# A change to a kernel

A Trainium2 kernel in Tile. Each change is traced through the code before it is run; then its result is given, and at the end why.

## The inputs

From the reference program:

~~~python
kernel_name = 'mk_gps_d2_gnn_r16_9b443a'
~~~

The reference program's inputs, by name, type and shape:

~~~text
x: float32 [625, 1024]
src: int32 [10000]
dst: int32 [10000]
L0_gnn_rms_w: float32 [1024]
L0_gnn_W_down: float32 [1024, 256]
L0_gnn_Wl: float32 [256, 256]
L0_gnn_Wr: float32 [256, 256]
L0_gnn_att: float32 [4, 64]
L0_gnn_W_up: float32 [256, 1024]
L0_mix_W_q: float32 [1024, 1024]
L0_mix_b_q: float32 [1024]
L0_mix_W_k: float32 [1024, 1024]
L0_mix_b_k: float32 [1024]
L0_mix_W_v: float32 [1024, 1024]
L0_mix_b_v: float32 [1024]
L0_mix_W_o: float32 [1024, 1024]
L0_mix_b_o: float32 [1024]
L0_ffn_w_gate: float32 [256, 1024]
L0_ffn_w_up: float32 [256, 1024]
L0_ffn_w_down: float32 [1024, 256]
L1_gnn_W_self0: float32 [1024, 1024]
L1_gnn_W_neigh0: float32 [1024, 1024]
L1_gnn_b0: float32 [1024]
L1_gnn_W_self1: float32 [1024, 1024]
L1_gnn_W_neigh1: float32 [1024, 1024]
L1_gnn_b1: float32 [1024]
L1_mix_Wq: float32 [1024, 1024]
L1_mix_bq: float32 [1024]
L1_mix_Wk: float32 [1024, 1024]
L1_mix_bk: float32 [1024]
L1_mix_Wv: float32 [1024, 1024]
L1_mix_bv: float32 [1024]
L1_mix_Wo: float32 [1024, 1024]
L1_mix_bo: float32 [1024]
L1_ffn_g1: float32 [1024]
L1_ffn_g2: float32 [1024]
L1_ffn_Wq: float32 [1024, 1024]
L1_ffn_Wkc: float32 [256, 1024]
L1_ffn_Wvc: float32 [256, 1024]
L1_ffn_Wo: float32 [1024, 1024]
L1_ffn_Wr: float32 [8, 1024]
L1_ffn_expert_bias: float32 [8]
L1_ffn_sW1: float32 [1024, 1024]
L1_ffn_sW2: float32 [1024, 1024]
L1_ffn_sW3: float32 [1024, 1024]
L1_ffn_eW1: float32 [8, 1024, 1024]
L1_ffn_eW2: float32 [8, 1024, 1024]
L1_ffn_eW3: float32 [8, 1024, 1024]
~~~

## The kernel

This version passes the check below. Parts that the changes do not touch are left out, as marked.

~~~python
from contextlib import ExitStack
import concourse.bass as bass
import concourse.tile as tile
from concourse import mybir
from concourse.masks import make_identity
from concourse._compat import with_exitstack
FP = mybir.dt.float32
BF = mybir.dt.bfloat16
HF = mybir.dt.float16
I32 = mybir.dt.int32
AF = mybir.ActivationFunctionType
ALU = mybir.AluOpType
AX = mybir.AxisListType
PSUM = bass.MemoryType.PSUM
DRAM = bass.MemoryType.DRAM
N = 625
NT = 5
P = 125
NP = 626
HN = 313
E = 10000
ET = E // P
EN = -(-E // 128)
EF = E // 128
ER = E - EF * 128
D = 1024
KC = D // 128
NE = 8
NB = 17
# ... lines 30 to 32 left out
BIG = 1.5 * 2.0**35
@with_exitstack
def gps_kernel(ctx: ExitStack, tc: tile.TileContext, w: dict, out: bass.AP):
    nc = tc.nc
    const = ctx.enter_context(tc.tile_pool(name="const", bufs=1))
    dram = ctx.enter_context(tc.tile_pool(name="dram", bufs=1, space=DRAM))
    psums = []
    def ps1(name):
        pool, n = psums[-1]
        return pool.tile([128, 512], FP, tag="ps1", name=name, bufs=n)
    def ps2(name):
        return psums[-1][0].tile([128, 2, 512], FP, tag="ps2", name=name, bufs=3)
    ident = const.tile([128, 128], FP, name="ident")
    make_identity(nc, ident)
    eps_ln = const.tile([128, 1], FP, name="eps_ln")
    nc.vector.memset(eps_ln, 1e-5)
    eps_6 = const.tile([128, 1], FP, name="eps_6")
    nc.vector.memset(eps_6, 1e-6)
    blockmask = const.tile([128, 128], FP, name="blockmask")
# ... lines 52 to 55 left out
    def copy(dst, src):
        turn[0] ^= 1
        if turn[0]:
            nc.vector.tensor_copy(dst, src)
        else:
            nc.scalar.activation(dst, src, AF.Copy)
    def rows(pool, src, lo, n, tag, bufs=2):
        t = pool.tile([128, n], FP, tag=tag, name=tag, bufs=bufs)
        nc.sync.dma_start(out=t, in_=src[:, lo:lo + n].to_broadcast([128, n]))
        return t
    class Half:
        def __init__(self, pool, src, c):
            v = src.rearrange("(k p) n -> p k n", p=128)
            self.parts = []
            for i in range(2):
                t = pool.tile([128, 4, 512], FP, tag="w", name="w")
                nc.sync.dma_start(out=t, in_=v[:, 4 * i:4 * i + 4, c * 512:(c + 1) * 512])
                self.parts.append(t)
        def __call__(self, k, lo=0, n=512):
            return self.parts[k // 4][:, k % 4, lo:lo + n]
    def group(dst, pairs):
        for i, (lhsT, rhs) in enumerate(pairs):
            nc.tensor.matmul(dst, lhsT=lhsT, rhs=rhs, start=(i == 0), stop=(i == len(pairs) - 1))
    def feat(name, pairs):
        p = ps2(name)
        for h in range(2):
            group(p[:, h, :HN], [(a, b[:, h * HN:(h + 1) * HN]) for a, b in pairs])
        return p[:, :, :HN]
    def halves(ap):
        return ap.rearrange("p (h n) -> p h n", h=2)
    def nodes(t):
        return slice(t * P, (t + 1) * P)
    def pad(T):
        nc.vector.memset(T[:, :, N:NP], 0.0)
    def transpose_in(T, t, src, finish=None):
        for h in range(2):
            p = ps1("ptr").rearrange("p (c n) -> p c n", c=4)
            for c in range(4):
                k = 4 * h + c
                nc.tensor.transpose(p[:, c, :P], src[:, k * 128:(k + 1) * 128], ident[:P, :P])
            dst = T[:, 4 * h:4 * h + 4, nodes(t)]
            if finish is None:
                copy(dst, p[:, :, :P])
            else:
                finish(dst, p[:, :, :P], h)
    def rows_dma(eng, dst, src):
        eng.dma_start(out=dst[0:112], in_=src[0:112])
        eng.dma_start(out=dst[112:P], in_=src[112:P])
    def norm_stats(pool):
        mv = pool.tile([P, NT, 2], FP, name="mv")
        rstd = pool.tile([P, NT], FP, name="rstd")
        for t in range(NT):
            src = x[:, t, :]
            st = pool.tile([P, 2, 6], FP, tag="st", name="st", bufs=2)
            for h in range(2):
                nc.vector.bn_stats(st[:, h, :], src[:, h * 512:(h + 1) * 512])
            nc.vector.bn_aggr(mv[:, t, :], st)
        nc.scalar.activation(rstd, mv[:, :, 1], AF.Sqrt, bias=eps_ln[:P], scale=1.0)
        nc.vector.reciprocal(rstd, rstd)
        return mv, rstd
    def normed(dst, t, stats):
        mv, rstd = stats
        nc.vector.tensor_scalar(dst, x[:, t, :], mv[:, t, 0:1], rstd[:, t:t + 1],
                                op0=ALU.subtract, op1=ALU.mult)
    def rms(dst, src, scratch):
        nc.scalar.activation(scratch, src, AF.Square, accum_out=dst)
        nc.scalar.activation(dst, dst, AF.Sqrt, bias=eps_6[:P], scale=1.0 / D)
        nc.vector.reciprocal(dst, dst)
    def keys_values(pool, wpool, mid, xnT, c, Wk, bk, Wv, bv, bufs=2):
        wk, wv = Half(wpool, Wk, c), Half(wpool, Wv, c)
        bk_t = rows(pool, bk, c * 512, 512, "bk_t", bufs=1)
        bv_t = rows(pool, bv, c * 512, 512, "bv_t", bufs=1)
        kf = mid([P, NT, 512], "kf")
        v = mid([P, NT, 4, 129], "v")
        nc.vector.memset(v[:, :, :, 128:129], 1.0)
        for t in range(NT):
            pk = ps1("pk")
            group(pk[:P], [(xnT[:, k, nodes(t)], wk(k)) for k in range(KC)])
            kb = pool.tile([P, 512], FP, tag="kb", name="kb", bufs=bufs)
            nc.vector.tensor_tensor(kb, pk[:P], bk_t[:P], op=ALU.add)
            ke = pool.tile([P, 512], FP, tag="ke", name="ke", bufs=bufs)
            nc.scalar.activation(ke, kb, AF.Exp)
            nc.scalar.activation(kb, kb, AF.Relu)
            nc.vector.scalar_tensor_tensor(kf[:, t, :], ke, 1.0, kb, op0=ALU.min, op1=ALU.add)
            pv = ps1("pv")
            group(pv[:P], [(xnT[:, k, nodes(t)], wv(k)) for k in range(KC)])
            nc.vector.tensor_tensor(v[:, t, :, 0:128],
                                    pv[:P].rearrange("p (a b) -> p a b", a=4),
                                    bv_t[:P].rearrange("p (a b) -> p a b", a=4), op=ALU.add)
        kv = pool.tile([128, 4, 256], FP, tag="kv", name="kv", bufs=2)
        for a in range(4):
            pkv = ps1("pkv")
            group(pkv[:, :129], [(kf[:, t, a * 128:(a + 1) * 128], v[:, t, a, :])
                                 for t in range(NT)])
            nc.vector.tensor_tensor(kv[:, a, 0:128], pkv[:, 0:128], blockmask, op=ALU.mult)
            ks = pool.tile([128, 1], FP, tag="ks", name="ks", bufs=2)
            nc.vector.tensor_copy(ks, pkv[:, 128:129])
            nc.vector.tensor_scalar(kv[:, a, 128:256], blockmask, ks, None, op0=ALU.mult)
        return kv
    def queries(pool, wpool, xnT, oT, c, kv, Wq, bq_t, bufs=2):
        wq = Half(wpool, Wq, c)
        for a in range(4):
            m = 4 * c + a
            pq = feat("pq", [(wq(k, a * 128, 128), xnT[:, k, :]) for k in range(KC)])
            qe = pool.tile([128, NP], FP, tag="qe", name="qe", bufs=bufs)
            nc.scalar.activation(halves(qe), pq, AF.Exp, bias=bq_t[:, m:m + 1])
            qf = pool.tile([128, NP], FP, tag="qf", name="qf", bufs=bufs)
            nc.scalar.activation(halves(qf), pq, AF.Relu, bias=bq_t[:, m:m + 1])
            nc.vector.scalar_tensor_tensor(qf, qe, 1.0, qf, op0=ALU.min, op1=ALU.add)
            pd = feat("pd", [(kv[:, a, 128:256], qf)])
            z = pool.tile([128, NP], FP, tag="qe", name="z", bufs=bufs)
            nc.vector.tensor_scalar(halves(z), pd, 1e-6, None, op0=ALU.add)
            nc.vector.reciprocal(z, z)
            po = feat("po", [(kv[:, a, 0:128], qf)])
            nc.vector.tensor_tensor(halves(oT[:, m, :]), po, halves(z), op=ALU.mult)
    def linear_attention(pool, wpool, mid, xnT, oT, Wq, bq, Wk, bk, Wv, bv):
        bq_t = pool.tile([128, KC], FP, name="bq_t")
        nc.sync.dma_start(out=bq_t, in_=bq)
        for c in range(2):
            kv = keys_values(pool, wpool, mid, xnT, c, Wk, bk, Wv, bv)
            queries(pool, wpool, xnT, oT, c, kv, Wq, bq_t)
    graph = ctx.enter_context(ExitStack())
# ... lines 178 to 399 stand in the diff
        nc.sync.dma_start(out=wgu[:, :, 0:256], in_=w["w_gate"].rearrange("(k p) n -> p k n", p=128))
        nc.sync.dma_start(out=wgu[:, :, 256:512], in_=w["w_up"].rearrange("(k p) n -> p k n", p=128))
        wdn = pool.tile([128, 2, D], FP, name="wdn")
        nc.sync.dma_start(out=wdn, in_=w["w_down"].rearrange("(k p) n -> p k n", p=128))
        part = pool.tile([128, 3], FP, name="part")
        views = [wgu[:, :, 0:256], wgu[:, :, 256:512], wdn]
        for i, v in enumerate(views):
            nc.vector.tensor_reduce(part[:, i:i + 1], v, AX.XY, ALU.add, apply_absolute_value=True)
        mean1 = pool.tile([128, 128], FP, name="mean1")
        nc.vector.memset(mean1, 1.0 / (256 * D))
        pm = ps1("pm")
        group(pm[:, 0:3], [(mean1, part)])
        wmean = pool.tile([128, 3], FP, name="wmean")
        nc.vector.tensor_scalar(wmean, pm[:, 0:3], 1e-5, None, op0=ALU.max)
        wscale = pool.tile([128, 3], FP, name="wscale")
        nc.vector.reciprocal(wscale, wmean)
        for i, v in enumerate(views):
            nc.vector.tensor_scalar(v, v, wscale[:, i:i + 1], 1.0, op0=ALU.mult, op1=ALU.min)
            nc.vector.tensor_scalar(v, v, -1.0, MAGIC, op0=ALU.max, op1=ALU.add)
            nc.vector.tensor_scalar(v, v, MAGIC, None, op0=ALU.subtract)
        def quantise(dst, src, r, tag):
            nc.vector.tensor_reduce(r, src, AX.X, ALU.max, apply_absolute_value=True)
            nc.vector.tensor_scalar(r, r, 1e-5, None, op0=ALU.max)
            s = pool.tile([P, 1], FP, tag=tag, name=tag, bufs=2)
            nc.vector.reciprocal(s, r)
            nc.vector.tensor_scalar(s, s, 127.0, None, op0=ALU.mult)
            nc.vector.tensor_scalar(r, r, 1.0 / 127.0, None, op0=ALU.mult)
            nc.vector.tensor_scalar(dst, src, s, 127.0, op0=ALU.mult, op1=ALU.min)
            nc.vector.tensor_scalar(dst, dst, -128.0, MAGIC, op0=ALU.max, op1=ALU.add)
        def unmagic(dst, src, h=0):
            nc.vector.tensor_scalar(dst, src, MAGIC, None, op0=ALU.subtract)
        stats = norm_stats(pool)
        qT = pool.tile([128, KC, N], FP, name="qT")
        rx = pool.tile([P, NT], FP, name="rx")
        rh = pool.tile([P, NT], FP, name="rh")
        for t in range(NT):
            xn = pool.tile([P, D], FP, tag="xn", name="xn", bufs=2)
            normed(xn, t, stats)
            quantise(xn, xn, rx[:, t:t + 1], "sx")
            transpose_in(qT, t, xn, unmagic)
        for t in range(NT):
            pgu = ps1("pgu")
            group(pgu[:P], [(qT[:, k, nodes(t)], wgu[:, k, :]) for k in range(KC)])
# ... lines 443 to 445 left out
            nc.scalar.activation(sg, pgu[:P, 0:256], AF.Sigmoid, scale=rgu[:, 0:1])
# ... lines 447 to 449 left out
            pt = ps1("phT").rearrange("p (c n) -> p c n", c=4)
            for c in range(2):
                nc.tensor.transpose(pt[:, c, :P], sg[:, c * 128:(c + 1) * 128], ident[:P, :P])
            hT = pool.tile([128, 2, P], FP, tag="hT", name="hT", bufs=2)
            unmagic(hT, pt[:, 0:2, :P])
            rd = pool.tile([P, 1], FP, tag="rd", name="rd", bufs=2)
            nc.vector.tensor_scalar(rd, wmean[:P, 2:3], rh[:, t:t + 1], None, op0=ALU.mult)
            for c in range(2):
                pp = ps1("pdn")
                group(pp[:P], [(hT[:, k, :], wdn[:, k, c * 512:(c + 1) * 512]) for k in range(2)])
                xc = x[:, t, c * 512:(c + 1) * 512]
                nc.vector.scalar_tensor_tensor(xc, pp[:P], rd, xc, op0=ALU.mult, op1=ALU.add)
    with ExitStack() as st2:
        pool = st2.enter_context(tc.tile_pool(name="l1", bufs=1))
        wpool = st2.enter_context(tc.tile_pool(name="l1w", bufs=4))
        big = st2.enter_context(tc.tile_pool(name="l1b", bufs=4))
        midp = st2.enter_context(tc.tile_pool(name="l1m", bufs=2))
        def mid(shape, name):
            return midp.tile(shape, FP, tag="mid", name=name)
        def bigT(name):
            return big.tile([128, KC, NP], FP, tag="big", name=name)
        ones = pool.tile([P, P], FP, name="ones")
        nc.vector.memset(ones, 1.0)
        for t in range(NT):
            nc.vector.tensor_tensor(CT[:, t, nodes(t)], CT[:, t, nodes(t)], ident[:P, :P], op=ALU.subtract)
        pdeg = ps2("pdeg")
        for h in range(2):
            group(pdeg[:P, h, :HN], [(ones, CT[:, s, h * HN:(h + 1) * HN]) for s in range(NT)])
        dinv = pool.tile([P, NP], FP, name="dinv")
        nc.vector.tensor_scalar(halves(dinv), pdeg[:P, :, :HN], 1.0, None, op0=ALU.max)
        nc.vector.reciprocal(dinv, dinv)
        for s in range(NT):
            nc.vector.tensor_tensor(CT[:, s, :], CT[:, s, :], dinv, op=ALU.mult)
# ... lines 483 to 485 left out
        xn = big.tile([P, NT, D], FP, tag="big", name="xn", padded_shape=[P, NT, D])
        xnT = bigT("xnT")
# ... lines 488 to 503 left out
        z = big.tile([P, NT, D], FP, tag="big", name="z")
# ... lines 505 to 510 left out
        oT = bigT("oT")
        linear_attention(pool, wpool, mid, xnT, oT, w["L1_Wq"], w["L1_bq"], w["L1_Wk"], w["L1_bk"],
                         w["L1_Wv"], w["L1_bv"])
        for c in range(2):
            b1_t = rows(pool, w["b1"], c * 512, 512, "b1_t", bufs=1)
            bo_t = rows(pool, w["L1_bo"], c * 512, 512, "bo_t", bufs=1)
            nc.vector.tensor_tensor(b1_t, b1_t, bo_t, op=ALU.add)
            ws, wo = Half(wpool, w["W_self1"], c), Half(wpool, w["L1_Wo"], c)
            for t in range(NT):
                xc = x[:, t, c * 512:(c + 1) * 512]
                nc.gpsimd.tensor_tensor(xc, xc, b1_t[:P], op=ALU.add)
                pp = ps1("px3")
# ... lines 523 to 527 left out
    wpool = ctx.enter_context(tc.tile_pool(name="moew", bufs=7))
# ... lines 529 to 538 left out
        nc.vector.tensor_tensor(dst, src, g, op=ALU.mult)
    attn = ctx.enter_context(ExitStack())
    pool = attn.enter_context(tc.tile_pool(name="moe", bufs=1))
    big = attn.enter_context(tc.tile_pool(name="moeb", bufs=3))
    def bigT(name):
        return big.tile([128, KC, NP], FP, tag="big", name=name)
# ... lines 545 to 555 left out
    X = big.tile([P, NT, D], FP, tag="big", name="X")
# ... lines 557 to 568 left out
        pk = feat("pkc", [(wkc[:, k, a * 128:(a + 1) * 128], nxT[:, k, :]) for k in range(KC)])
        copy(halves(kcT[:, a, :]), pk)
    for t in range(NT):
        pv = ps1("pvc")
# ... lines 573 to 576 left out
        wq = Half(wpool, w["Wq"], c)
# ... lines 578 to 583 left out
            pT = pool.tile([P, NT, NP], FP, tag="pT", name="pT", bufs=1)
# ... lines 585 to 593 left out
                den = pool.tile([P, 1], FP, tag="den", name="den", bufs=2)
# ... lines 595 to 605 left out
        wo = Half(wpool, w["Wo"], c)
# ... lines 607 to 628 left out
        pl = ps1("plg")
# ... lines 630 to 643 left out
    nc.gpsimd.iota(num, pattern=[[0, NT], [1, NE]], base=-99, channel_multiplier=0,
                   allow_small_or_imprecise_dtypes=True)
# ... lines 646 to 665 left out
    before = pool.tile([P, P], FP, name="before")
# ... lines 667 to 698 left out
    nc.vector.tensor_tensor(rank, rank, first_blk.unsqueeze(1).to_broadcast([P, NT, NE]), op=ALU.add)
# ... lines 700 to 710 left out
    nc.vector.scalar_tensor_tensor(at_s, at_p, float(NB), at_b, op0=ALU.mult, op1=ALU.add)
    token = pool.tile([P, NT], I32, name="token")
    nc.gpsimd.iota(token, pattern=[[P, NT]], base=0, channel_multiplier=1)
# ... lines 714 to 725 left out
    nc.gpsimd.iota(blk, pattern=[[1, NB], [0, NE]], base=0, channel_multiplier=0,
                   allow_small_or_imprecise_dtypes=True)
# ... lines 728 to 733 left out
    count = nc.values_load(meta[0:1, NB:NB + 1], min_val=0, max_val=NB,
                           skip_runtime_bounds_check_because="a sum of eight clamped counts of blocks")
# ... lines 736 to 774 left out
        py = ps2("pyb")
# ... lines 776 to 877 left out
~~~

## The check

Each version is built for the chip and then run in the instruction-level simulator with its race detector on. The run must end, and the outputs must be finite and agree with the reference within bounds. A version can fail by a data race, a semaphore race, a deadlock, NaN or inf, wrong values, a read of memory that it has not written, or a refusal by the build. The simulator fills memory that was never written with NaN and refuses most reads of bytes that still belong to an earlier tile. Tile gives a tile its slot at its first write; tiles of one tag take their slots in the order in which the code first writes them, while other ready work may be reordered; a deadlock over slots is found when the kernel is built.

## Change 1, to the kernel above

~~~diff
--- before.py
+++ after.py
@@ -178,222 +178,457 @@
     gpool = graph.enter_context(tc.tile_pool(name="graph", bufs=1))
     CT = gpool.tile([P, NT, NP], FP, name="CT")
     xrows = w["x"].rearrange("(t p) d -> t p d", p=P)
+    class Stream:
+        def __init__(self):
+            self.open = []
+        def __call__(self, prep=None, pe=None, after=None, after2=None):
+            if prep is not None:
+                prep()
+            for steps in self.open:
+                if steps:
+                    steps.pop(0)()
+            self.open = [steps for steps in self.open if steps]
+            if pe is not None:
+                pe()
+            self.open.append([f for f in (after, after2) if f is not None])
+        def flush(self):
+            while self.open:
+                self()
+                self.open = [steps for steps in self.open if steps]
     with ExitStack() as st0:
+        st0.enter_context(tc.manual_schedule(engines={
+            mybir.EngineType.PE, mybir.EngineType.DVE, mybir.EngineType.Activation,
+            mybir.EngineType.Pool, mybir.EngineType.SP}))
         main = st0.enter_context(tc.tile_pool(name="l0", bufs=1))
         wpool = st0.enter_context(tc.tile_pool(name="l0w", bufs=6))
         big = st0.enter_context(tc.tile_pool(name="l0b", bufs=2))
         midp = st0.enter_context(tc.tile_pool(name="l0m", bufs=4))
+        do = Stream()
         def mid(shape, name):
             return midp.tile(shape, FP, tag="mid", name=name)
         goT = main.tile([128, 2, N], FP, name="goT")
         xl1 = main.tile([P, NT, 4, 65], FP, name="xl1")
-        kvs = []
         bq_t = main.tile([128, KC], FP, name="bq_t")
         scores = dram.tile([128 * 3080, 4], FP, name="scores")
         sview = scores[0:N * N, :].rearrange("(t p s) h -> t p (s h)", t=NT, p=P)
-        xnT = big.tile([128, KC, NP], FP, tag="big", name="xnT")
+        xnT = big.tile([128, KC, NP], FP, tag="big", name="xnT", padded_shape=[128, KC, 640])
         with ExitStack() as edges:
             pool = edges.enter_context(tc.tile_pool(name="l0e", bufs=1))
-            psA = edges.enter_context(tc.tile_pool(name="psA", bufs=1, space=PSUM))
-            psums.append((psA, 3))
-            xin = []
-            for i in range(3):
-                xi = mid([P, 2, D], "xin")
-                for j in range(2 if i < 2 else 1):
-                    rows_dma(nc.sync, xi[:, j, :], xrows[2 * i + j])
-                    xin.append(xi[:, j, :])
+            psA = edges.enter_context(ExitStack())
+            psums.append((psA.enter_context(tc.tile_pool(name="psA", bufs=1, space=PSUM)), 3))
+            xin = big.tile([P, NT, D], FP, tag="big", name="xin")
+            rows_dma(nc.sync, xin[:, 0, :], xrows[0])
             si = pool.tile([128, EN], I32, name="si")
             di = pool.tile([128, EN], I32, name="di")
             for dst, name in ((si, "src"), (di, "dst")):
                 flat = w[name].rearrange("a b -> (a b)")
                 nc.scalar.dma_start(out=dst[:, 0:EF], in_=flat[0:128 * EF].rearrange("(p t) -> p t", t=EF))
                 nc.scalar.dma_start(out=dst[0:ER, EF:EN], in_=flat[128 * EF:E].rearrange("(p t) -> p t", t=1))
+            rw = pool.tile([128, KC], FP, name="rw")
+            nc.scalar.dma_start(out=rw, in_=w["rms_w"])
             wd = wpool.tile([128, KC, 256], FP, tag="w", name="wd")
             nc.sync.dma_start(out=wd, in_=w["W_down"].rearrange("(k p) n -> p k n", p=128))
-            rw = pool.tile([128, KC], FP, name="rw")
-            nc.scalar.dma_start(out=rw, in_=w["rms_w"])
+            for t in range(1, NT):
+                rows_dma(nc.sync, xin[:, t, :], xrows[t])
             wlr = wpool.tile([128, 2, 512], FP, tag="w", name="wlr")
             nc.sync.dma_start(out=wlr[:, :, 0:256], in_=w["gat_Wl"].rearrange("(k p) n -> p k n", p=128))
             nc.sync.dma_start(out=wlr[:, :, 256:512], in_=w["gat_Wr"].rearrange("(k p) n -> p k n", p=128))
             att = pool.tile([128, 256], FP, name="att")
             nc.scalar.dma_start(out=att, in_=w["att"].to_broadcast([128, 256]))
             nc.scalar.dma_start(out=bq_t, in_=w["L0_bq"])
+            places = pool.tile([128, NP], HF, name="places")
+            nc.gpsimd.iota(places, pattern=[[1, NP]], base=0, channel_multiplier=0,
+                           allow_small_or_imprecise_dtypes=True)
             far = pool.tile([128, 440], FP, name="far")
             nc.gpsimd.memset(far, FAR)
-            nc.sync.dma_start(out=scores.rearrange("(p a b) h -> p a (b h)", p=128, a=28),
-                              in_=far.unsqueeze(1).to_broadcast([128, 28, 440]))
+            sf = pool.tile([128, EN], FP, name="sf")
+            df = pool.tile([128, EN], FP, name="df")
+            for dst, src in ((sf, si), (df, di)):
+                nc.vector.memset(dst[:, EF:EN], -1.0)
+                nc.vector.tensor_copy(dst[:, 0:EF], src[:, 0:EF])
+                nc.vector.tensor_copy(dst[0:ER, EF:EN], src[0:ER, EF:EN])
+            up = pool.tile([128, EN], FP, name="up")
+            nc.vector.tensor_scalar(up, df, float(HN), None, op0=ALU.is_ge)
+            dm = pool.tile([128, EN], FP, name="dm")
+            nc.vector.scalar_tensor_tensor(dm, up, -float(HN), df, op0=ALU.mult, op1=ALU.add)
+            nc.vector.tensor_scalar(up, up, 4095.0, 1.0, op0=ALU.mult, op1=ALU.add)
+            at = pool.tile([128, EN], I32, name="at")
+            nc.vector.scalar_tensor_tensor(at, df, float(N), sf, op0=ALU.mult, op1=ALU.add)
             pad(xnT)
-            nc.vector.tensor_tensor(wd, wd, rw.unsqueeze(2).to_broadcast([128, KC, 256]), op=ALU.mult)
             nc.vector.memset(xl1[:, :, :, 64:65], 1.0)
+            rwb = rw.unsqueeze(2).to_broadcast([128, KC, 256])
+            counting = iter([(lo, hi, t) for lo, hi in ((0, 27), (27, 53), (53, EN)) for t in range(lo, hi)])
+            part = {}
+            def count():
+                lo, hi, t = next(counting, (0, 0, 0))
+                if not hi:
+                    return False
+                def prep():
+                    od = pool.tile([128, HN + 1], BF, tag="od", name="od", bufs=3)
+                    nc.vector.tensor_scalar(od, places[:, 0:HN + 1], dm[:, t:t + 1], up[:, t:t + 1],
+                                            op0=ALU.is_equal, op1=ALU.mult)
+                    os = pool.tile([128, NP], BF, tag="os", name="os", bufs=3)
+                    nc.vector.tensor_scalar(os, places, sf[:, t:t + 1], None, op0=ALU.is_equal)
+                    part["od"], part["os"] = od, os
+                def pe():
+                    if t == lo:
+                        part["pc"] = psums[-1][0].tile([128, NT, 512], FP, tag="pct", name="pct", bufs=1)
+                    for j in range(NT):
+                        nc.tensor.matmul(part["pc"][:P, j, :HN], lhsT=part["os"][:, nodes(j)],
+                                         rhs=part["od"][:, :HN], start=(t == lo), stop=(t == hi - 1))
+                def decode():
+                    for j in range(0, NT, 2):
+                        js = slice(j, min(j + 2, NT))
+                        n = js.stop - j
+                        low, high, v = CT[:, js, 0:HN], CT[:, js, HN:NP], part["pc"][:P, js, :HN]
+                        u = pool.tile([P, 2, HN], FP, tag="u", name="u", bufs=1)[:, 0:n, :]
+                        nc.vector.tensor_scalar(u, v, 1728.0, BIG, op0=ALU.subtract, op1=ALU.add)
+                        nc.vector.tensor_scalar(u, u, BIG, None, op0=ALU.subtract)
+                        if lo == 0:
+                            nc.vector.tensor_tensor(low, v, u, op=ALU.subtract)
+                            nc.vector.tensor_scalar(high, u, 1.0 / 4096, None, op0=ALU.mult)
+                        else:
+                            nc.vector.scalar_tensor_tensor(high, u, 1.0 / 4096, high, op0=ALU.mult, op1=ALU.add)
+                            nc.vector.tensor_tensor(u, v, u, op=ALU.subtract)
+                            nc.vector.tensor_tensor(low, low, u, op=ALU.add)
+                    if hi == EN:
+                        for s in range(NT):
+                            nc.vector.tensor_tensor(CT[:, s, nodes(s)], CT[:, s, nodes(s)], ident[:P, :P],
+                                                    op=ALU.add)
+                do(prep, pe, decode if t == hi - 1 else None)
+                return True
             xlr = mid([P, NT, 512], "xlr")
             xl_d = dram.tile([N, 256], FP, name="xl_d")
             xr_d = dram.tile([N, 256], FP, name="xr_d")
             mv = pool.tile([P, NT, 2], FP, name="mv")
             rstd = pool.tile([P, NT], FP, name="rstd")
             r0 = pool.tile([P, NT], FP, name="r0")
-            for t in range(NT):
+            hold = {}
+            def norm(t):
                 st = pool.tile([P, 2, 6], FP, tag="st", name="st", bufs=2)
                 for h in range(2):
-                    nc.vector.bn_stats(st[:, h, :], xin[t][:, h * 512:(h + 1) * 512])
+                    nc.vector.bn_stats(st[:, h, :], xin[:, t, h * 512:(h + 1) * 512])
                 nc.vector.bn_aggr(mv[:, t, :], st)
-                rs, var, rr = rstd[:, t:t + 1], mv[:, t, 1:2], r0[:, t:t + 1]
-                nc.scalar.activation(rs, var, AF.Sqrt, bias=eps_ln[:P], scale=1.0)
+                rs = rstd[:, t:t + 1]
+                nc.scalar.activation(rs, mv[:, t, 1:2], AF.Sqrt, bias=eps_ln[:P], scale=1.0)
                 nc.vector.reciprocal(rs, rs)
-                xn = pool.tile([P, D], FP, tag="xn", name="xn", bufs=1)
-                nc.vector.tensor_scalar(xn, xin[t], mv[:, t, 0:1], rs, op0=ALU.subtract, op1=ALU.mult)
-                transpose_in(xnT, t, xn)
-                nc.vector.scalar_tensor_tensor(rr, var, rs, rs, op0=ALU.mult, op1=ALU.mult)
-                nc.scalar.activation(rr, rr, AF.Sqrt, bias=eps_6[:P], scale=1.0)
-                nc.vector.reciprocal(rr, rr)
-                pd = ps1("pxd")
-                group(pd[:P, :256], [(xnT[:, k, nodes(t)], wd[:, k, :]) for k in range(KC)])
-                xd = pool.tile([P, 256], FP, tag="xd", name="xd", bufs=2)
-                nc.vector.tensor_scalar(xd, pd[:P, :256], rr, None, op0=ALU.mult)
-                pt = ps1("pxdT").rearrange("p (c n) -> p c n", c=4)
-                for c in range(2):
-                    nc.tensor.transpose(pt[:, c, :P], xd[:, c * 128:(c + 1) * 128], ident[:P, :P])
-                xdT = pool.tile([128, 2, P], FP, tag="xdT", name="xdT", bufs=2)
-                copy(xdT, pt[:, 0:2, :P])
-                pl = ps1("plr")
-                group(pl[:P], [(xdT[:, k, :], wlr[:, k, :]) for k in range(2)])
-                nc.scalar.activation(xlr[:, t, :], pl[:P], AF.Copy)
-                rows_dma(nc.scalar, xl_d.rearrange("(t p) e -> t p e", p=P)[t], xlr[:, t, 0:256])
-                rows_dma(nc.scalar, xr_d.rearrange("(t p) e -> t p e", p=P)[t], xlr[:, t, 256:512])
-                nc.vector.tensor_copy(xl1[:, t, :, 0:64],
-                                      xlr[:, t, 0:256].rearrange("p (h e) -> p h e", h=4))
-            sf = pool.tile([128, EN], FP, name="sf")
-            df = pool.tile([128, EN], FP, name="df")
-            for dst, src in ((sf, si), (df, di)):
-                nc.vector.memset(dst[:, EF:EN], -1.0)
-                nc.vector.tensor_copy(dst[:, 0:EF], src[:, 0:EF])
-                nc.vector.tensor_copy(dst[0:ER, EF:EN], src[0:ER, EF:EN])
-            at = pool.tile([128, EN], I32, name="at")
-            nc.vector.scalar_tensor_tensor(at, df, float(N), sf, op0=ALU.mult, op1=ALU.add)
+                nc.vector.tensor_scalar(xin[:, t, :], xin[:, t, :], mv[:, t, 0:1], rs,
+                                        op0=ALU.subtract, op1=ALU.mult)
+            def turn_x(t):
+                do(None, lambda: transpose_in(xnT, t, xin[:, t, :]))
+            def down(t):
+                def prep():
+                    rr, rs = r0[:, t:t + 1], rstd[:, t:t + 1]
+                    nc.vector.scalar_tensor_tensor(rr, mv[:, t, 1:2], rs, rs, op0=ALU.mult, op1=ALU.mult)
+                    nc.scalar.activation(rr, rr, AF.Sqrt, bias=eps_6[:P], scale=1.0)
+                    nc.vector.reciprocal(rr, rr)
+                def pe():
+                    hold["pd"] = ps1("pxd")
+                    group(hold["pd"][:P, :256], [(xnT[:, k, nodes(t)], wd[:, k, :]) for k in range(KC)])
+                def after():
+                    hold["xd"] = pool.tile([P, 256], FP, tag="xd", name="xd", bufs=2)
+                    nc.vector.tensor_scalar(hold["xd"], hold["pd"][:P, :256], r0[:, t:t + 1], None, op0=ALU.mult)
+                do(prep, pe, after)
+            def turn_down(t):
+                def pe():
+                    hold["pt"] = ps1("pxdT").rearrange("p (c n) -> p c n", c=4)
+                    for c in range(2):
+                        nc.tensor.transpose(hold["pt"][:, c, :P], hold["xd"][:, c * 128:(c + 1) * 128],
+                                            ident[:P, :P])
+                def after():
+                    hold["xdT"] = pool.tile([128, 2, P], FP, tag="xdT", name="xdT", bufs=2)
+                    nc.vector.tensor_copy(hold["xdT"], hold["pt"][:, 0:2, :P])
+                do(None, pe, after)
+            def left_right(t):
+                def pe():
+                    hold["pl"] = ps1("plr")
+                    group(hold["pl"][:P], [(hold["xdT"][:, k, :], wlr[:, k, :]) for k in range(2)])
+                def after():
+                    nc.scalar.activation(xlr[:, t, :], hold["pl"][:P], AF.Copy)
+                    rows_dma(nc.scalar, xl_d.rearrange("(t p) e -> t p e", p=P)[t], xlr[:, t, 0:256])
+                    rows_dma(nc.scalar, xr_d.rearrange("(t p) e -> t p e", p=P)[t], xlr[:, t, 256:512])
+                do(None, pe, after)
+            for _ in range(4):
+                count()
+            nc.vector.tensor_tensor(wd, wd, rwb, op=ALU.mult)
+            norm(0)
+            for t in range(NT):
+                turn_x(t)
+                count()
+                if t + 1 < NT:
+                    norm(t + 1)
+                down(t)
+                count()
+                turn_down(t)
+                count()
+                left_right(t)
+            do.flush()
+            nc.sync.dma_start(out=scores.rearrange("(p a b) h -> p a (b h)", p=128, a=28),
+                              in_=far.unsqueeze(1).to_broadcast([128, 28, 440]))
             def score(dst, m, n, p):
                 nc.vector.scalar_tensor_tensor(m, m, 0.2, m, op0=ALU.mult, op1=ALU.max)
                 nc.vector.tensor_tensor(m, m, att[0:p].unsqueeze(1).to_broadcast([p, n, 256]), op=ALU.mult)
                 nc.vector.tensor_reduce(dst, m.rearrange("p t (h e) -> p t h e", h=4), AX.X, ALU.add)
             es = pool.tile([128, EN, 4], FP, name="es")
-            G = 3
-            for lo in list(range(0, EF, G)) + [EF]:
-                p, n = (128, min(G, EF - lo)) if lo < EF else (ER, 1)
-                a = pool.tile([128, G, 256], FP, tag="ga", name="ga", bufs=2)
-                b = pool.tile([128, G, 256], FP, tag="gb", name="gb", bufs=2)
-                for j in range(n):
-                    for dst, src, ix in ((a, xl_d, si), (b, xr_d, di)):
+            G = 2
+            groups = [(lo, min(G, EF - lo), 128) for lo in range(0, EF, G)] + [(EF, 1, ER)]
+            ab = {}
+            def gather(g, j):
+                lo, n, p = groups[g]
+                if j == 0:
+                    ab[g] = [pool.tile([128, G, 256], FP, tag=k, name=k, bufs=3) for k in ("ga", "gb")]
+                if j < n:
+                    for dst, src, ix in ((ab[g][0], xl_d, si), (ab[g][1], xr_d, di)):
                         nc.gpsimd.indirect_dma_start(
                             out=dst[0:p, j, :], out_offset=None, in_=src[:, :],
                             in_offset=bass.IndirectOffsetOnAxis(ap=ix[0:p, lo + j:lo + j + 1], axis=0))
+            def score_group(g):
+                lo, n, p = groups[g]
+                a, b = ab.pop(g)
                 m = a[0:p, 0:n, :]
                 nc.vector.tensor_tensor(m, m, b[0:p, 0:n, :], op=ALU.add)
                 score(es[0:p, lo:lo + n, :], m, n, p)
-                for j in range(lo, lo + n):
+            def scatter(g, j):
+                lo, n, p = groups[g]
+                if j < n:
                     nc.gpsimd.indirect_dma_start(
-                        out=scores[:, :], out_offset=bass.IndirectOffsetOnAxis(ap=at[0:p, j:j + 1], axis=0),
-                        in_=es[0:p, j, :], in_offset=None)
+                        out=scores[:, :],
+                        out_offset=bass.IndirectOffsetOnAxis(ap=at[0:p, lo + j:lo + j + 1], axis=0),
+                        in_=es[0:p, lo + j, :], in_offset=None)
             own = pool.tile([P, NT, 4], FP, name="own")
-            for t in range(NT):
-                m = pool.tile([P, 1, 256], FP, tag="xd", name="gs", bufs=2)
-                nc.vector.tensor_tensor(m[:, 0, :], xlr[:, t, 0:256], xlr[:, t, 256:512], op=ALU.add)
-                score(own[:, t:t + 1, :], m, 1, P)
-            diagonal = scores[0:N * (N + 1), :].rearrange("(d s) h -> d s h", s=N + 1)[:, 0, :]
-            for t in range(NT):
-                rows_dma(nc.scalar, diagonal[nodes(t), :], own[:, t, :])
-            up = pool.tile([128, EN], FP, name="up")
-            nc.vector.tensor_scalar(up, df, float(HN), None, op0=ALU.is_ge)
-            dm = pool.tile([128, EN], FP, name="dm")
-            nc.vector.scalar_tensor_tensor(dm, up, -float(HN), df, op0=ALU.mult, op1=ALU.add)
-            nc.vector.tensor_scalar(up, up, 4095.0, 1.0, op0=ALU.mult, op1=ALU.add)
-            places = pool.tile([128, NP], HF, name="places")
-            nc.gpsimd.iota(places, pattern=[[1, NP]], base=0, channel_multiplier=0,
-                           allow_small_or_imprecise_dtypes=True)
-            chunks = [(0, 27), (27, 53), (53, EN)]
-            for lo, hi in chunks:
-                pc = psA.tile([128, NT, 512], FP, tag="pct", name="pct", bufs=1)
-                for t in range(lo, hi):
-                    od = pool.tile([128, HN + 1], BF, tag="od", name="od", bufs=3)
-                    nc.vector.tensor_scalar(od, places[:, 0:HN + 1], dm[:, t:t + 1], up[:, t:t + 1],
-                                            op0=ALU.is_equal, op1=ALU.mult)
-                    os = pool.tile([128, NP], BF, tag="os", name="os", bufs=3)
-                    nc.vector.tensor_scalar(os, places, sf[:, t:t + 1], None, op0=ALU.is_equal)
-                    for j in range(NT):
-                        nc.tensor.matmul(pc[:P, j, :HN], lhsT=os[:, nodes(j)], rhs=od[:, :HN],
-                                         start=(t == lo), stop=(t == hi - 1))
-                low, high = CT[:, :, 0:HN], CT[:, :, HN:NP]
-                v = pc[:P, :, :HN]
-                u = pool.tile([P, NT, HN], FP, tag="u", name="u", bufs=1)
-                nc.vector.tensor_scalar(u, v, 1728.0, BIG, op0=ALU.subtract, op1=ALU.add)
-                if lo == 0:
-                    nc.vector.tensor_scalar(u, u, BIG, None, op0=ALU.subtract)
-                    nc.vector.tensor_scalar(high, u, 1.0 / 4096, None, op0=ALU.mult)
-                    nc.vector.tensor_tensor(low, v, u, op=ALU.subtract)
-                else:
-                    nc.vector.tensor_scalar(u, u, BIG, None, op0=ALU.subtract)
-                    nc.vector.scalar_tensor_tensor(high, u, 1.0 / 4096, high, op0=ALU.mult, op1=ALU.add)
-                    nc.vector.tensor_tensor(u, v, u, op=ALU.subtract)
-                    nc.vector.tensor_tensor(low, low, u, op=ALU.add)
-            for t in range(NT):
-                nc.vector.tensor_tensor(CT[:, t, nodes(t)], CT[:, t, nodes(t)], ident[:P, :P], op=ALU.add)
-            kvs = [keys_values(main, wpool, mid, xnT, c, w["L0_Wk"], w["L0_bk"], w["L0_Wv"], w["L0_bv"], bufs=1)
-                   for c in range(2)]
+            def self_loops():
+                for t in range(NT):
+                    m = pool.tile([P, 1, 256], FP, tag="xd", name="gs", bufs=2)
+                    nc.vector.tensor_tensor(m[:, 0, :], xlr[:, t, 0:256], xlr[:, t, 256:512], op=ALU.add)
+                    score(own[:, t:t + 1, :], m, 1, P)
+                    nc.vector.tensor_copy(xl1[:, t, :, 0:64],
+                                          xlr[:, t, 0:256].rearrange("p (h e) -> p h e", h=4))
+                diagonal = scores[0:N * (N + 1), :].rearrange("(d s) h -> d s h", s=N + 1)[:, 0, :]
+                for t in range(NT):
+                    rows_dma(nc.scalar, diagonal[nodes(t), :], own[:, t, :])
+            beat = dict(us=0.0, g=0)
+            def work(us):
+                beat["us"] += us
+                while beat["us"] >= 7.0 * beat["g"] and beat["g"] < len(groups) + 2:
+                    g = beat["g"]
+                    beat["g"] += 1
+                    if g == 1:
+                        self_loops()
+                    if 1 <= g <= len(groups):
+                        score_group(g - 1)
+                    for j in range(G):
+                        if g < len(groups):
+                            gather(g, j)
+                        if g >= 2:
+                            scatter(g - 2, j)
+            states = []
+            def keys_and_values(c, fill):
+                wk, wv = Half(wpool, w["L0_Wk"], c), Half(wpool, w["L0_Wv"], c)
+                bk_t = rows(main, w["L0_bk"], c * 512, 512, "bk_t", bufs=1)
+                bv_t = rows(main, w["L0_bv"], c * 512, 512, "bv_t", bufs=1)
+                kf = mid([P, NT, 512], "kf")
+                v = mid([P, NT, 4, 129], "v")
+                nc.gpsimd.memset(v[:, :, :, 128:129], 1.0)
+                kv = main.tile([128, 4, 256], FP, tag="kv", name="kv", bufs=2)
+                states.append(kv)
+                def key(t):
+                    def pe():
+                        hold["pk", t] = ps1("pk")
+                        group(hold["pk", t][:P], [(xnT[:, k, nodes(t)], wk(k)) for k in range(KC)])
+                    def after():
+                        kb = main.tile([P, 512], FP, tag="kb", name="kb", bufs=1)
+                        nc.vector.tensor_tensor(kb, hold.pop(("pk", t))[:P], bk_t[:P], op=ALU.add)
+                        ke = main.tile([P, 512], FP, tag="ke", name="ke", bufs=1)
+                        nc.scalar.activation(ke, kb, AF.Exp)
+                        nc.scalar.activation(kb, kb, AF.Relu)
+                        hold["k", t] = ke, kb
+                    def after2():
+                        ke, kb = hold.pop(("k", t))
+                        nc.vector.scalar_tensor_tensor(kf[:, t, :], ke, 1.0, kb, op0=ALU.min, op1=ALU.add)
+                    do(None, pe, after, after2)
+                    work(6.9)
+                def value(t):
+                    def pe():
+                        hold["pv", t] = ps1("pv")
+                        group(hold["pv", t][:P], [(xnT[:, k, nodes(t)], wv(k)) for k in range(KC)])
+                    def after():
+                        nc.vector.tensor_tensor(v[:, t, :, 0:128],
+                                                hold.pop(("pv", t))[:P].rearrange("p (a b) -> p a b", a=4),
+                                                bv_t[:P].rearrange("p (a b) -> p a b", a=4), op=ALU.add)
+                    do(None, pe, after)
+                    work(6.9)
+                def state(a):
+                    def pe():
+                        hold["pkv", a] = ps1("pkv")
+                        group(hold["pkv", a][:, :129], [(kf[:, t, a * 128:(a + 1) * 128], v[:, t, a, :])
+                                                        for t in range(NT)])
+                    def after():
+                        pkv = hold.pop(("pkv", a))
+                        nc.vector.tensor_tensor(kv[:, a, 0:128], pkv[:, 0:128], blockmask, op=ALU.mult)
+                        ks = main.tile([128, 1], FP, tag="ks", name="ks", bufs=2)
+                        nc.vector.tensor_copy(ks, pkv[:, 128:129])
+                        nc.vector.tensor_scalar(kv[:, a, 128:256], blockmask, ks, None, op0=ALU.mult)
+                    do(None, pe, after)
+                    work(3.0)
+                for t in range(NT):
+                    key(t)
+                    for _ in range(fill):
+                        if count():
+                            work(1.1)
+                    value(t)
+                    for _ in range(fill):
+                        if count():
+                            work(1.1)
+                return [lambda a=a: state(a) for a in range(4)]
+            work(0.0)
+            states0 = keys_and_values(0, 6)
+            while count():
+                work(1.1)
+            for f in states0:
+                f()
+            states1 = keys_and_values(1, 0)
+            do.flush()
+            psA.close()
             psums.pop()
-        psB = ctx.enter_context(tc.tile_pool(name="psB", bufs=1, space=PSUM, reuse_waits="tile"))
-        psums.append((psB, 2))
+            psB = ctx.enter_context(tc.tile_pool(name="psB", bufs=1, space=PSUM, reuse_waits="tile"))
+            psums.append((psB, 2))
+            lateq = edges.enter_context(tc.tile_pool(name="l0q", bufs=1))
+            oT = big.tile([128, KC, NP], FP, tag="big", name="oT", padded_shape=[128, KC, 640])
+            wq = [Half(wpool, w["L0_Wq"], c) for c in range(2)]
+            wo = []
+            def query(m):
+                def pe():
+                    hold["pq"] = feat("pq", [(wq[m // 4](k, m % 4 * 128, 128), xnT[:, k, :]) for k in range(KC)])
+                def after():
+                    pq = hold["pq"]
+                    qe = lateq.tile([128, NP], FP, tag="qe", name="qe", bufs=1)
+                    nc.scalar.activation(halves(qe), pq, AF.Exp, bias=bq_t[:, m:m + 1])
+                    qf = lateq.tile([128, NP], FP, tag="qf", name="qf", bufs=2)
+                    nc.scalar.activation(halves(qf), pq, AF.Relu, bias=bq_t[:, m:m + 1])
+                    nc.vector.scalar_tensor_tensor(qf, qe, 1.0, qf, op0=ALU.min, op1=ALU.add)
+                    hold["qf", m] = qf
+                do(None, pe, after)
+                work(8.5)
+            def answer(m):
+                kv, a = states[m // 4], m % 4
+                def pe():
+                    hold["pdo"] = [feat("pd", [(kv[:, a, 128:256], hold["qf", m])]),
+                                   feat("po", [(kv[:, a, 0:128], hold["qf", m])])]
+                def after():
+                    pd, po = hold["pdo"]
+                    z = lateq.tile([128, NP], FP, tag="qe", name="z", bufs=1)
+                    nc.vector.tensor_scalar(halves(z), pd, 1e-6, None, op0=ALU.add)
+                    nc.vector.reciprocal(z, z)
+                    nc.vector.tensor_tensor(halves(oT[:, m, :]), po, halves(z), op=ALU.mult)
+                do(None, pe, after)
+                work(3.5)
+            query(0)
+            for f in states1:
+                f()
+            for m in range(KC):
+                if m + 1 < KC:
+                    query(m + 1)
+                answer(m)
+                if m == 3 or m == 7:
+                    wo.append(Half(wpool, w["L0_Wo"], m // 4))
+            do.flush()
+            while beat["g"] < len(groups) + 2:
+                work(7.0)
         xpool = ctx.enter_context(tc.tile_pool(name="xpool", bufs=1, side="right", reuse_waits="tile"))
         x = xpool.tile([P, NT, D], FP, name="x")
-        late = st0.enter_context(tc.tile_pool(name="l0q", bufs=1, reuse_waits="tile"))
-        oT = big.tile([128, KC, NP], FP, tag="big", name="oT")
-        for c in range(2):
-            queries(late, wpool, xnT, oT, c, kvs[c], w["L0_Wq"], bq_t)
+        late = st0.enter_context(tc.tile_pool(name="l0r", bufs=1, reuse_waits="tile"))
+        wu = wpool.tile([128, 2, D], FP, tag="w", name="wu")
+        nc.sync.dma_start(out=wu, in_=w["W_up"].rearrange("(k p) n -> p k n", p=128))
         bo_t = rows(late, w["L0_bo"], 0, D, "bo_t", bufs=1)
-        wo = [Half(wpool, w["L0_Wo"], c) for c in range(2)]
         for t in range(NT):
             rows_dma(nc.sync, x[:, t, :], xrows[t])
-            nc.vector.tensor_tensor(x[:, t, :], x[:, t, :], bo_t[:P], op=ALU.add)
-            for c in range(2):
-                xc = x[:, t, c * 512:(c + 1) * 512]
-                pp = ps1("px1")
-                group(pp[:P], [(oT[:, k, nodes(t)], wo[c](k)) for k in range(KC)])
-                nc.vector.tensor_tensor(xc, pp[:P], xc, op=ALU.add)
-        wu = wpool.tile([128, 2, D], FP, tag="w", name="wu")
-        nc.sync.dma_start(out=wu, in_=w["W_up"].rearrange("(k p) n -> p k n", p=128))
-        for t in range(NT):
-            sc = mid([P, N, 4], "sc")
-            rows_dma(nc.scalar, sc.rearrange("p s h -> p (s h)"), sview[t])
+        def mixed(t):
+            def prep():
+                nc.vector.tensor_tensor(x[:, t, :], x[:, t, :], bo_t[:P], op=ALU.add)
+            def pe():
+                hold["px", t] = ps2("px1")
+                for c in range(2):
+                    for k in range(KC):
+                        nc.tensor.matmul(hold["px", t][:P, c, :], lhsT=oT[:, k, nodes(t)], rhs=wo[c](k),
+                                         start=(k == 0), stop=False)
+            do(prep, pe)
+        def load_scores(t):
+            hold["sc", t] = mid([P, N, 4], "sc")
+            rows_dma(nc.gpsimd, hold["sc", t].rearrange("p s h -> p (s h)"), sview[t])
+        def exps(t):
+            sc = hold.pop(("sc", t))
             mx = late.tile([P, 4], FP, tag="mx", name="mx", bufs=2)
             nc.vector.tensor_reduce(mx, sc.rearrange("p s h -> p h s"), AX.X, ALU.max)
             nc.vector.tensor_scalar(mx, mx, -1.0, None, op0=ALU.mult)
             ex = mid([P, 4, N], "ex")
             for h in range(4):
                 nc.scalar.activation(ex[:, h, :], sc[:, :, h], AF.Exp, bias=mx[:, h:h + 1], scale=1.0)
-            pT = mid([P, NT, 4, P], "pT")
+            hold["ex", t] = ex
+        def turn_exps(t):
+            ex, pT = hold.pop(("ex", t)), mid([P, NT, 4, P], "pT")
+            hold["pT", t] = pT
             for s in range(NT):
-                pp = ps1("pexT").rearrange("p (h n) -> p h n", h=4)
+                def pe():
+                    pp = hold["pp"] = ps1("pexT").rearrange("p (h n) -> p h n", h=4)
+                    for h in range(4):
+                        nc.tensor.transpose(pp[:P, h, :P], ex[:, h, nodes(s)], ident[:P, :P])
+                def after(s=s):
+                    nc.vector.tensor_tensor(pT[:, s], hold["pp"][:P, :, :P],
+                                            CT[:, s, nodes(t)].unsqueeze(1).to_broadcast([P, 4, P]),
+                                            op=ALU.mult)
+                do(None, pe, after)
+        def sums(t):
+            pT = hold.pop(("pT", t))
+            def pe():
+                pg4 = hold["pg"] = ps1("pg")[:, :260].rearrange("p (h e) -> p h e", h=4)
                 for h in range(4):
-                    nc.tensor.transpose(pp[:P, h, :P], ex[:, h, nodes(s)], ident[:P, :P])
-                nc.vector.tensor_tensor(pT[:, s], pp[:P, :, :P],
-                                        CT[:, s, nodes(t)].unsqueeze(1).to_broadcast([P, 4, P]),
-                                        op=ALU.mult)
-            pg = ps1("pg")
-            pg4 = pg[:, :260].rearrange("p (h e) -> p h e", h=4)
-            for h in range(4):
-                group(pg4[:P, h, :], [(pT[:, s, h, :], xl1[:, s, h, :]) for s in range(NT)])
-            den = late.tile([P, 4], FP, tag="den", name="den", bufs=2)
-            nc.vector.tensor_scalar(den, pg4[:P, :, 64], 1e-16, None, op0=ALU.add)
-            nc.vector.reciprocal(den, den)
-            go = late.tile([P, 4, 64], FP, tag="go", name="go", bufs=2)
-            nc.vector.tensor_tensor(go, pg4[:P, :, 0:64],
-                                    den.unsqueeze(2).to_broadcast([P, 4, 64]), op=ALU.mult)
-            pt = ps1("pgoT").rearrange("p (c n) -> p c n", c=4)
-            for c in range(2):
-                nc.tensor.transpose(pt[:, c, :P], go.rearrange("p h e -> p (h e)")[:, c * 128:(c + 1) * 128],
-                                    ident[:P, :P])
-            copy(goT[:, :, nodes(t)], pt[:, 0:2, :P])
-            for c in range(2):
-                xc = x[:, t, c * 512:(c + 1) * 512]
-                pp = ps1("px1g")
-                group(pp[:P], [(goT[:, k, nodes(t)], wu[:, k, c * 512:(c + 1) * 512]) for k in range(2)])
-                nc.vector.tensor_tensor(xc, pp[:P], xc, op=ALU.add)
+                    group(pg4[:P, h, :], [(pT[:, s, h, :], xl1[:, s, h, :]) for s in range(NT)])
+            def after():
+                pg4 = hold["pg"]
+                den = late.tile([P, 4], FP, tag="den", name="den", bufs=2)
+                nc.vector.tensor_scalar(den, pg4[:P, :, 64], 1e-16, None, op0=ALU.add)
+                nc.vector.reciprocal(den, den)
+                go = hold["go"] = late.tile([P, 4, 64], FP, tag="go", name="go", bufs=2)
+                nc.vector.tensor_tensor(go, pg4[:P, :, 0:64],
+                                        den.unsqueeze(2).to_broadcast([P, 4, 64]), op=ALU.mult)
+            do(None, pe, after)
+        def turn_sums(t):
+            def pe():
+                pt = hold["pt"] = ps1("pgoT").rearrange("p (c n) -> p c n", c=4)
+                go = hold["go"].rearrange("p h e -> p (h e)")
+                for c in range(2):
+                    nc.tensor.transpose(pt[:, c, :P], go[:, c * 128:(c + 1) * 128], ident[:P, :P])
+            def after():
+                nc.scalar.activation(goT[:, :, nodes(t)], hold["pt"][:, 0:2, :P], AF.Copy)
+            do(None, pe, after)
+        def up_again(t):
+            px = hold.pop(("px", t))
+            def pe():
+                for c in range(2):
+                    for k in range(2):
+                        nc.tensor.matmul(px[:P, c, :], lhsT=goT[:, k, nodes(t)],
+                                         rhs=wu[:, k, c * 512:(c + 1) * 512], start=False, stop=(k == 1))
+            def after():
+                nc.vector.tensor_tensor(x[:, t, :].rearrange("p (c n) -> p c n", c=2), px[:P],
+                                        x[:, t, :].rearrange("p (c n) -> p c n", c=2), op=ALU.add)
+            do(None, pe, after)
+        load_scores(0)
+        load_scores(1)
+        mixed(0)
+        exps(0)
+        mixed(1)
+        for t in range(NT):
+            turn_exps(t)
+            if t + 1 < NT:
+                exps(t + 1)
+            sums(t)
+            if t + 2 < NT:
+                load_scores(t + 2)
+                mixed(t + 2)
+            turn_sums(t)
+            do()
+            up_again(t)
+        do.flush()
     with ExitStack() as st1:
         pool = st1.enter_context(tc.tile_pool(name="q0", bufs=1))
         wgu = pool.tile([128, KC, 512], FP, name="wgu")
~~~

### Trace

1. Hunk by hunk.
 - `Stream`: delays each step's `after`/`after2` by one or two calls; `manual_schedule` pins all five engines to code order.
 - Tag `big` (2 slots): `xnT` padded to 640 columns, new `xin` [P, 5, 1024], later `oT`.
 - Edge pool `l0e`: `xn` gone, `u` cut to [P,2,HN], `ga`/`gb` become 2 columns × 3 slots.
 - PSUM: `psA` (3 `ps1` + one 5-bank `pct`) closes early; `psB` (2 `ps1` + 3 two-bank `ps2`) opens inside `edges`.
 - Counting, gathers, scores and scatters are interleaved with keys and values; the diagonal is now written before the scatters.
 - Pool `l0q` now opens inside `edges`, `l0r` is new; queries are pipelined; `px1` stays open in PSUM from `mixed` to `up_again`.
 - Tag `mid` (4): `xlr`, `kf`, `v`, then `sc`, `ex`, `pT`. Tag `w` (6): `wd`, `wlr`, Halves, `wu`.

2. Stream order. A call runs `prep`, then one step of each open list, then `pe`, then appends its own list. Is a shared entry such as `hold["pd"]` overwritten before its `after` reads it? `down(t)` sets it in `pe`; the next call runs `after` before its own `pe`. The same holds for `pt`, `pl`, `pp`, `pq`, `pg`. In `turn_exps`, `pe` uses `s` at once and the delayed one binds `s=s`. `flush` filters the empty lists and ends. Closed.

3. Counting. EN = 79, chunks end at 27, 53, 79. Four counts come first, then three per node tile (15), then 2·5·6 = 60: 79 in all. At t=26 `decode` joins the open list; the call for t=27 runs `prep`, then `decode`, which reads the old `part["pc"]`, and only then allocates the new `pct`. With one slot, its first matmul waits on decode reads already issued on VectorE. The last `decode` runs in the call of `state(0)`, long before `CT` is read. `js` is (0,2), (2,4), (4,5); `u` is sliced to n=1 for the last. BIG has a spacing of 4096 as before. `od` has 3 slots and is released by matmuls of earlier trips. Closed.

4. Node loop. Does `turn_x(0)` read a normalised `xin`? `norm(0)` precedes the loop and `norm(t+1)` comes before `turn_x(t+1)`; each scales in place. `down` reads `xnT` written by the copies within `turn_x`. `left_right` reads `xdT`, written by the step that the intervening `count()` runs. The column-625 pad is written by `pad(xnT)`. `rows_dma` fills partitions 0..124 of each `xin` row group, the only ones read. Closed by those writes.

5. Slots of `big` and `w` under fixed order. `oT` is the third `big` tile and takes `xin`'s slot; `xin` is last read in `turn_x(4)`. In `w`: `wd`, `wlr`, two `wk0`, two `wv0` fill six. `wk1` takes `wd` and `wlr`, whose uses end before the flush; `wv1` takes `wk0`, last used in `key(4)`. `wq` needs four: `wv0` and `wk1`, both finished. The first `wo` takes `wv1`; the second, after m=7, takes `wq[0]`, finished at `query(3)`; `wu` takes a `wq[1]` part. No wait points forward.

6. Slots of `mid`. `xlr`, `v0`, `kf0` and two of the second half make five. The fifth needs `xlr`, whose last readers are in `self_loops` (g=1), issued once 7 µs of work are counted, within the first key/value pair. Later: `sc0`, `sc1`, `ex0`, `pT0` fill four; `ex1` takes `sc0` (read by `exps(0)`); `sc2` takes `sc1` or `ex0`, both already fully read in code; `pT1` and `ex2` follow with `pT0` and the other dead ones. At most four are live. Closed.

7. Keys and queries. `kb`, `ke` have one slot: with fill 0, `value(0)` runs `key0.after`, `key(1)` runs `key0.after2`, and only `value(1)` allocates the next pair. For c=0 the `count()` calls after `key(4)` and `value(4)`, and for c=1 `do.flush()`, run `value4.after` and `key4.after2` before `state(0)`'s matmuls, so `v` and `kf` are complete. `bk_t`, `bv_t` are reloaded after the states of c=0, past their last reads. Queries: `qf[m+1]` is written in `answer(m)`'s call before its matmuls; live are m and m+1, two slots. `qe` and `z` share one slot in strict sequence. `pq` is drained before `pd`, `po` are taken, so three `ps2` suffice. Closed.

8. Gathers and scatters. `groups` has 39 of 2 plus one of 16 partitions = 40; beats 0..41. At g: score g-1, gather g, scatter g-2. First: gather 0. Middle, g=20: score 19, gather 20, scatter 18. Last, g=41: scatter 39. The final loop completes every beat before `load_scores`. The Trainium skill's DMA page says issue order does not order DMAs and the completion semaphore must be waited on; fill, diagonal, scatters and `sview` reads all go through the tile `scores`, whose accesses Tile orders. A self edge writes the same score as the diagonal, so the new order changes nothing. `xl_d` writes precede gather 0 the same way.

9. Open PSUM accumulation. Can another start clear `px1` bits? The Trainium skill's PSUM page says a first matmul clears its whole bank over the quadrants written, and live tiles do not share a bank. Each `c` of `px1` has its own bank; `up_again` adds with `start=False`. Three are live at `mixed(2)` (px 0, 1, 2), equal to the bufs. `mixed(3)` comes after `up_again(0)`'s read, issued in `turn_exps(1)`. `goT` for `up_again` is written by the bare `do()`. `go` is set before `turn_sums`' matmuls. Closed.

10. Space at the peak, each tile rounded to 32 bytes: const 1088, `CT` 12544, `l0` 26720, `w` 49152, `big` 40960, `mid` 41344 = 171808. `l0e`: indices and constants 6336, `od` 1920, `os` 3840, `u` 2528, statistics 256, `xd` 2048, `xdT` 2048, `es` 1280, `ga`/`gb` 12288, `own` 96 = 32640. `l0q`: 3·2528 = 7584. Total 212032, against about 212,800: about 800 to spare. The old peak by the same sum is 211392. Lines 52 to 55 are left out but unchanged. PSUM: 3+5 = 8, then 2+6 = 8 banks. It fits, narrowly.

11. Operands. The new GpSimd work is SBUF memsets, a DMA into `sc` and indirect DMAs; none touch PSUM. VectorE forms take at most one PSUM tensor. The closures use `pool` while it still names `l0e`. `psA.close()` follows a flush, so no `psA` tile is used later.

12. Weighing. No fault was found. The riskiest new access is the long-open `px1` accumulation; `start=False` in `up_again` with three `ps2` slots closes it. The space margin of about 800 bytes is the remaining doubt. Forecast: it passes.

Verdict before the run: it passes the check (chance of passing: 77 in 100).

### Result

The version passed the check. It also gave the right result on a Trainium2 chip.

## Why change 1 passed

A near version produced NaN or inf:

~~~text
NonfiniteError: xl_d_151 has 5120 nan elements, 15.625% of the runs that the gather moves
~~~

From that version to this one:

~~~diff
--- before.py
+++ after.py
@@ -363,4 +363,5 @@
                 count()
                 left_right(t)
+            do.flush()
             nc.sync.dma_start(out=scores.rearrange("(p a b) h -> p a (b h)", p=128, a=28),
                               in_=far.unsqueeze(1).to_broadcast([128, 28, 440]))
@@ -503,8 +504,8 @@
                     qe = lateq.tile([128, NP], FP, tag="qe", name="qe", bufs=1)
                     nc.scalar.activation(halves(qe), pq, AF.Exp, bias=bq_t[:, m:m + 1])
-                    qf = lateq.tile([128, NP], FP, tag="qf", name="qf", bufs=1)
+                    qf = lateq.tile([128, NP], FP, tag="qf", name="qf", bufs=2)
                     nc.scalar.activation(halves(qf), pq, AF.Relu, bias=bq_t[:, m:m + 1])
                     nc.vector.scalar_tensor_tensor(qf, qe, 1.0, qf, op0=ALU.min, op1=ALU.add)
-                    hold["qf"] = qf
+                    hold["qf", m] = qf
                 do(None, pe, after)
                 work(8.5)
@@ -512,6 +513,6 @@
                 kv, a = states[m // 4], m % 4
                 def pe():
-                    hold["pdo"] = [feat("pd", [(kv[:, a, 128:256], hold["qf"])]),
-                                   feat("po", [(kv[:, a, 0:128], hold["qf"])])]
+                    hold["pdo"] = [feat("pd", [(kv[:, a, 128:256], hold["qf", m])]),
+                                   feat("po", [(kv[:, a, 0:128], hold["qf", m])])]
                 def after():
                     pd, po = hold["pdo"]
@@ -526,6 +527,6 @@
                 f()
             for m in range(KC):
-                if m:
-                    query(m)
+                if m + 1 < KC:
+                    query(m + 1)
                 answer(m)
                 if m == 3 or m == 7:
~~~

The riskiest place is the handover from `left_right(4)` to the first gather. `left_right` defers its `after`, which fills `xlr[:, t, :]` and sends rows to `xl_d` and `xr_d`, until the next `do` call. For t = 4 no such call follows inside the node loop. The added `do.flush()` runs it, so rows 500 to 624 are written before `work(0.0)` issues both columns of gather 0.

Without that line, `work(0.0)` meets `0.0 >= 7.0 * 0` and gathers at once. The pending `after` would run only in the first `do` of `key(0)`, after those gathers in code. Tile derives its dependencies from the order in which the code issues accesses, so a gather issued ahead of that write does not wait for it. The other lines that differ concern `qf` and the order of the queries, all later in code than this gather.

The message fits: one gather column moves 128 × 256 = 32768 elements, and 5120 are 20 rows of 256, which is 15.625%. So 20 of 128 indices likely pointed into rows 500 to 624, still NaN. It names `xl_d_151`, so the fault was caught at the gather itself. The deciding rule, that a delayed write must be issued before its reader, comes from the code; the message confirms the unwritten bytes.

The trace in hindsight. Step 8 touched the deciding place: "`xl_d` writes precede gather 0 the same way". The statement is true of this version, but it credits Tile's ordering and does not name `do.flush()`, which puts the last tile's write first in code. Step 12 ranked the open `px1` accumulation as riskiest; the near version's run points to the deferred `xl_d` write.

The recounts hold: 4 + 15 + 60 = 79 counts, 40 groups, beats 0 to 41, and 212032 bytes against about 212,800. The space sum in step 10 rested partly on left-out lines; the build's acceptance settles that doubt.

To carry over. When a change defers writes through a software pipeline, take the last trip of each loop and check that its pending step is issued before the first later reader, including a reader issued outside the pipeline's own calls.
